# A change to a kernel

A Trainium2 kernel in raw Bass. Each change is traced through the code before it is run; then its result is given, and at the end why.

## The inputs

The reference program's inputs, by name, type and shape:

~~~text
L0_attn_x: float32 [8, 512, 128]
L0_attn_norm_w: float32 [128]
L0_attn_in_proj_w: float32 [772, 128]
L0_attn_conv_w: float32 [256, 1, 4]
L0_attn_conv_b: float32 [256]
L0_attn_A_log: float32 [4]
L0_attn_D: float32 [4]
L0_attn_dt_bias: float32 [4]
L0_attn_out_proj_w: float32 [128, 256]
L0_ffn_Wg: float32 [8, 128]
L0_ffn_W1: float32 [8, 512, 128]
L0_ffn_b1: float32 [8, 512]
L0_ffn_Wo: float32 [128, 256]
L0_ffn_bo: float32 [128]
L1_attn_ln_w: float32 [128]
L1_attn_ln_b: float32 [128]
L1_attn_Wh: float32 [128, 512]
L1_attn_bh: float32 [512]
L1_attn_Wqk: float32 [128, 128]
L1_attn_bqk: float32 [128]
L1_attn_qk_w: float32 [4, 128]
L1_attn_qk_b: float32 [4, 128]
L1_attn_rel_table: float32 [32]
L1_attn_Wout: float32 [256, 128]
L1_attn_bout: float32 [128]
L1_ffn_w_gate: int32 [384, 128]
L1_ffn_w_up: int32 [384, 128]
L1_ffn_w_down: int32 [128, 384]
~~~

## The kernel

This version passes the check below. Parts that the changes do not touch are left out, as marked.

~~~python
import concourse.bass as bass
from concourse import mybir
from contextlib import ExitStack
ALU = mybir.AluOpType
ACT = mybir.ActivationFunctionType
AX = mybir.AxisListType
F32 = mybir.dt.float32
F32R = mybir.dt.float32r
BF16 = mybir.dt.bfloat16
I32 = mybir.dt.int32
U32 = mybir.dt.uint32
P = 128
SEQS, TOK = 8, 512
CH = TOK // P
NT = SEQS * CH
HEADS, HD = 4, 64
INNER = HEADS * HD
EXPERTS, HID = 8, 256
GROUP = 32
FFN = 384
LN_EPS, RMS_EPS, TOP_EPS = 1e-5, 1e-6, 1e-9
# ... lines 22 to 25 left out
GTILES = tuple(2 * n // P + EXPERTS - 1 for n in GCAP)
# ... lines 27 to 37 left out
def build(nc, x_in, vectors, rows, in_wT, W1T, b1, squares, W4, b4, Wff, out):
    ctx = ExitStack()
    with ctx:
        def sb(name, shape, dt=F32):
            return ctx.enter_context(nc.sbuf_tensor(name, shape, dt))
        def sem(name):
            return ctx.enter_context(nc.semaphore(name))
        X = sb("X", [P, SEQS, CH, P])
        RES = sb("RES", [P, SEQS, CH, P])
# ... lines 47 to 49 left out
        def bank(b):
            return ps[:, b, :]
        ident = sb("ident", [P, P])
        identb = sb("identb", [P, P], BF16)
        zero = sb("zero", [P, P])
# ... lines 55 to 68 stand in the diff
        w_in_hi = sb("w_in_hi", [P, 772], F32R)
        w_in_lo = sb("w_in_lo", [P, 772], F32R)
        w_dt = sb("w_dt", [P, 2, HEADS], F32R)
        w1 = RES[:].rearrange("p s c d -> p s (c d)")
        w1_hi = sb("w1_hi", [P, EXPERTS, 512], F32R)
        w1_lo = sb("w1_lo", [P, EXPERTS, 512], F32R)
        columns = sb("columns", [P, 23])
        normw, convb, dskip, lnw, lnb = (columns[:, a:b] for a, b in ((0, 1), (9, 11), (11, 13), (13, 14), (14, 15)))
        convw = columns[:, 1:9].rearrange("p (h k) -> p h k", h=2)
        qkw, qkb = columns[:, 15:19], columns[:, 19:23]
        shared = sb("shared", [P, 296])
        alog, dtb, table = shared[:, 0:4], shared[:, 4:8], shared[0:GROUP, 8:40]
# ... lines 81 to 84 left out
        wg = w4[:, 640:648]
        w4s = sb("w4s", [P, 640])
# ... lines 87 to 94 left out
        Zr = [sb(f"Z{k}", [P, CH, P]) for k in range(4)]
        Z = Zr[0]
        add = sb("add", [P, CH, P])
        z_cols, near, before = w_in[:, 0:TOK], w_in[:, TOK:TOK + P], w_in[:, TOK + P:TOK + 2 * P]
        stats_t = sb("stats_t", [P, CH, 6])
# ... lines 100 to 106 stand in the diff
        x_shift = sb("x_shift", [P, SEQS, CH])
        x_rstd = sb("x_rstd", [P, SEQS, CH])
# ... lines 109 to 115 left out
        pickb = sb("pickb", [P, CH, EXPERTS], BF16)
# ... lines 117 to 123 stand in the diff
        weight = sb("weight", [P, SEQS, CH])
# ... lines 125 to 127 left out
        tile_expert = sb("tile_expert", [1, 2, 48], I32)
        tile_rows = sb("tile_rows", [1, 2, 48], I32)
        z1 = sb("z1", [P, CH, P])
# ... lines 131 to 137 stand in the diff
        g_rows = [nc.dram_tensor(f"g_rows{g}", [GTILES[g] * P, HID], F32, kind="Internal").ap() for g in range(2)]
        early = ExitStack()
        def sb(name, shape, dt=F32):
            return early.enter_context(nc.sbuf_tensor(name, shape, dt))
        XT_hi = sb("XT_hi", [P, SEQS, TOK], F32R)
        XT_lo = sb("XT_lo", [P, SEQS, TOK], F32R)
        NC = NT * HEADS
        dt_t, ecum_t, etail_t, dec_t = (sb(n, [P, SEQS, CH, HEADS]) for n in ("dt_t", "ecum_t", "etail_t", "dec_t"))
        expA = sb("expA", [P, HEADS])
        parts = sb("parts", [P, NT, P], BF16)
# ... lines 148 to 150 left out
        b1r = work[0:1]
# ... lines 152 to 154 left out
        lnb_avg = gz[1][:, 0, 0:P]
# ... lines 156 to 161 left out
        b4r = state[0:1, 0:640]
# ... lines 163 to 176 stand in the diff
        ZT_hi = [sb(f"ZT_hi{k}", [P, TOK], F32R) for k in range(2)]
# ... lines 178 to 199 left out
        x_loaded, w1_loaded, weights_loaded, rel_written, rel_loaded = (
            sem(n) for n in ("x_loaded", "w1_loaded", "weights_loaded", "rel_written", "rel_loaded"))
        consts, fillers = sem("consts"), sem("fillers")
        set_v, set_t, set_a, set_g = sem("set_v"), sem("set_t"), sem("set_a"), sem("set_g")
        parts_written, rows_moved, out_stored = sem("parts_written"), sem("rows_moved"), sem("out_stored")
# ... lines 205 to 215 stand in the diff
                             "wlo_made", "resD_made"))
        xs_made, ladd_made, x_final = sem("xs_made"), sem("ladd_made"), sem("x_final")
        taps_made, conv2_made = sem("A_taps"), sem("A_conv2")
        early_loaded, resA_made = sem("early_loaded"), sem("resA_made")
        proj_made, tap_made, conv_made, bc_made, th_made, xc_made, tz_made, gz_made = (
            sem("A_" + n) for n in ("proj", "tap", "conv", "bc", "th", "xc", "tz", "gz"))
        G_made, T_made, D_made, E_made, M_made, dtx_made, btok_made, wdtx_made = (
            sem("A_" + n) for n in ("G", "T", "D", "E", "M", "dtx", "btok", "wdtx"))
# ... lines 224 to 231 left out
        zvar_made, zpow_made, rvar_made, rpow_made, ln_step = (
            sem(n) for n in ("zvar", "zpow", "rvar", "rpow", "ln_step"))
# ... lines 234 to 246 left out
        NEARLY, NLOADS = 4, 4
# ... lines 248 to 276 left out
        def gseqs(g):
# ... lines 278 to 283 stand in the diff
            else:
# ... lines 285 to 287 left out
        SCATTER_AT = {14: ((0, 0),), 15: ((0, 1),), 16: ((0, 2),), 18: ((0, 3), (1, 0)), 19: ((1, 1),), 20: ((1, 2),),
                      22: ((1, 3), (2, 0)), 23: ((2, 1),), 24: ((2, 2),), 26: ((2, 3), (3, 0)), 27: ((3, 1),),
                      28: ((3, 2), (3, 3)), 30: ((4, 0),), 31: ((4, 1),), 32: ((4, 2), (4, 3)),
                      34: ((5, 0), (5, 1)), 35: ((5, 2), (5, 3)), 38: ((6, 0), (6, 1)), 39: ((6, 2), (6, 3)),
# ... lines 292 to 297 stand in the diff
        MOE_AT = (14, 16, 18, 20, 22, 24, 26, 28, 30, 32, 33, 34)
        @block.sync
        def _(sp):
            def x_pair(j):
                sp.dma_start(X[:].rearrange("p (j two) c d -> p j (two c) d", two=2)[:, j],
                             x_pairs[j].rearrange("(c p) d -> p c d", p=P)).then_inc(x_loaded, 16)
            def w1_pair(j):
                sp.dma_start(w1.rearrange("p (j two) n -> p j two n", two=2)[:, j],
                             w1_pairs[j].rearrange("e p n -> p e n")).then_inc(w1_loaded, 16)
# ... lines 307 to 322 left out
            for dst, src in ((out_weights[:], squares.rearrange("k p n -> p k n")), (w4[:], W4), (b4r[:], b4),
                             (wffn_i, Wff)):
                sp.dma_start(dst, src).then_inc(weights_loaded, 16)
            next_w1(2)
# ... lines 327 to 337 stand in the diff
            sp.wait_ge(fillers, 1)
            for g in range(P // GROUP):
                sp.dma_start(near[GROUP * g:GROUP * (g + 1), GROUP * g:GROUP * (g + 1)],
# ... lines 341 to 379 left out
            for i in range(0, SEQS):
                sp.wait_ge(x_final, i + 1)
                sp.dma_start(out[i].rearrange("(c p) d -> p c d", p=P), X[:, i]).then_inc(out_stored, 16)
            sp.wait_ge(out_stored, 16 * SEQS)
# ... lines 384 to 390 stand in the diff
            pool.memset(zero[:], 0.0).then_inc(set_g, 1)
# ... lines 392 to 419 stand in the diff
                pool.wait_ge(zvar_made, n - SEQS + 1)
                pool.wait_ge(z_made, n * CH)
                pool.tensor_tensor(rstds[:, 0:k], vars_t[:, 0:k], mhalf[:, 0:k], ALU.pow).then_inc(zpow_made, 1)
            def res_power(stage, i):
                pool.wait_ge(rvar_made, RES_AT[stage, i] + 1)
                pool.tensor_tensor(rtemp[:, 0] if stage == 2 else res_rstd[:, i], rvar[:], mhalf[:, 0], ALU.pow)\
# ... lines 426 to 446 left out
            def gate(step, place):
# ... lines 448 to 452 left out
# ... lines 453 to 464 stand in the diff
                    .then_inc(consts, 1)
            pool.memset(counts[:], 0.0).then_inc(consts, 1)
            pool.memset(onesb[:], 1.0).then_inc(consts, 1)
            pool.memset(upto[:], 1.0).then_inc(consts, 1)
            pool.wait_ge(consts, 11)
            pool.affine_select(out=upto[:], in_=upto[:], compare_op=ALU.is_ge, fill=0.0, base=0,
                               pattern=[[1, EXPERTS], [-1, EXPERTS]], channel_multiplier=0).then_inc(consts, 1)
            pool.affine_select(out=earlier[:], in_=onesb[:], compare_op=ALU.is_ge, fill=0.0, base=-1,
                               pattern=[[1, P]], channel_multiplier=-1).then_inc(consts, 1)
# ... lines 474 to 490 stand in the diff
# ... lines 491 to 493 left out
            def decayedA(i, c):
                pool.wait_ge(dtx_made, i * CH + c + 1)
                pool.wait_ge(S_made, i * 3 + c)
                pool.tensor_tensor(wdtx[:].rearrange("p (h d) -> p h d", h=HEADS),
# ... lines 498 to 595 left out
        def _(act):
# ... lines 597 to 601 left out
            def z(stage, i, tiles=range(CH)):
                n = stage * SEQS + i
                if tiles[0] == 0:
                    act.wait_ge(scale_made, n + 1)
# ... lines 606 to 610 left out
                    elif stage == 2 and i < 2:
                        act.wait_ge(z_cols_T, SEQS)
# ... lines 613 to 623 stand in the diff
            def gate(step, place):
                for i, at in gate_at(step):
                    if place == 0 and at in (5, 6):
                        z(1, i, range(2 * at - 10, 2 * at - 8))
                    if place == 0 and at == 7:
                        act.wait_ge(z_cols_T, i + 1)
                        act.wait_ge(logits_made, i)
                        act.activation(z_cols, bank(7), ACT.Copy).then_inc(z_cols_made, 1)
            act.wait_ge(early_loaded, 16 * NEARLY)
            act.activation(expA[:], alog[:], ACT.Exp).then_inc(expA_made, 1)
            act.wait_ge(set_v, 1)
# ... lines 635 to 661 stand in the diff
                act.activation(u[:, half], bank(half), ACT.Identity, bias=convb[:, half:half + 1],
                               scale=convw[:, half, 3:4]).then_inc(tap_made, 1)
                if half == 1:
                    act.wait_ge(conv2_made, i * 3)
                    for k in range(1, 4):
                        act.activation(taps[k - 1], bank(1), ACT.Identity,
                                       scale=convw[:, 1, 3 - k:4 - k]).then_inc(taps_made, 1)
# ... lines 669 to 680 stand in the diff
# ... lines 681 to 867 left out
        def _(dve):
            steps_ln = [0]
            def ln_op(ins):
                steps_ln[0] += 1
                ins.then_inc(ln_step, 1)
            def stats(stage, i):
                bn_stats(stage, i)
                bn_aggr(stage, i)
            def scales(stage, i):
                n = stage * SEQS + i
                dve.wait_ge(zpow_made, n - SEQS + 1)
                dve.wait_ge(z_made, n * CH)
                k = 1 if stage == 2 else 0
                if stage == 3:
                    dve.scalar_tensor_tensor(shift[:], mv[:, :, 0], -1.0, rstds[:, k], ALU.mult, ALU.mult)\
                       .then_inc(scale_made, 1)
                else:
                    ln_op(dve.scalar_tensor_tensor(prod[:], mv[:, :, 0], -1.0, rstds[:, k], ALU.mult, ALU.mult))
                    dve.wait_ge(ln_step, steps_ln[0])
                    dve.tensor_scalar(shift[:], prod[:], 1.0, None, ALU.add).then_inc(scale_made, 1)
                if stage == 2:
                    dve.tensor_copy(x_rstd[:, i], rstds[:, 0]).then_inc(xs_made, 1)
                    dve.scalar_tensor_tensor(x_shift[:, i], mv[:, :, 0], -1.0, rstds[:, 0], ALU.mult, ALU.mult)\
                       .then_inc(xs_made, 1)
            def bn_stats(stage, i):
                n = stage * SEQS + i
                dve.wait_ge(mv_made, n * CH)
                if stage > 0:
                    dve.wait_ge(x_new, n - SEQS + 1)
                for c in range(CH):
                    dve.bn_stats(stats_t[:, c], X[:, i, c]).then_inc(stats_made, 1)
            def bn_aggr(stage, i):
                n = stage * SEQS + i
                dve.wait_ge(stats_made, (n + 1) * CH)
                dve.wait_ge(scale_made, n)
                for c in range(CH):
                    dve.bn_aggr(mv[:, c], stats_t[:, c]).then_inc(mv_made, 1)
                if stage > 0:
                    dve.wait_ge(mv_made, (n + 1) * CH)
                    dve.wait_ge(zpow_made, n - SEQS)
                    ins = dve.tensor_scalar(vars_t[:, 0], mv[:, :, 1], LN_EPS, None, ALU.add)
                    if stage == 2:
                        ins = dve.tensor_scalar(vars_t[:, 1], mv[:, :, 1], 1.0 + LN_EPS, LN_EPS * LN_EPS, ALU.mult, ALU.add)
                    ins.then_inc(zvar_made, 1)
# ... lines 912 to 932 left out
            def lo(stage, i, dst, src):
                dve.wait_ge(hi_made, HI_AT[stage] + i + 1)
                dve.tensor_tensor(dst, bank(5), src.bitcast(F32), ALU.subtract).then_inc(lo_made, 1)
# ... lines 936 to 1083 left out
            def gate(step, place):
                for i, at in gate_at(step):
# ... lines 1086 to 1099 left out
                        x_add(1, i)
# ... lines 1101 to 1137 stand in the diff
                dve.tensor_scalar(shifted[:, 0:16], table[:, 0:16], root, None, ALU.mult).then_inc(shifted_made, 1)
                for k in sorted(set(BUCKETS[16:])):
                    first, many = BUCKETS.index(k), BUCKETS.count(k)
# ... lines 1141 to 1176 stand in the diff
                else:
                    dve.wait_ge(conv_made, i * 3 + k - 1)
# ... lines 1179 to 1206 stand in the diff
                return a.rearrange("p (h d) -> p h d", h=HEADS)
            def byhead(a, i, c):
                return a[:, i, c, :].unsqueeze(2).to_broadcast([P, HEADS, HD])
# ... lines 1210 to 1285 left out
                    stepA(i, c, par, first, last)
# ... lines 1287 to 1292 stand in the diff
            chunk_in(0, 0)
            decayed(0, 0)
            dve.wait_ge(consts, 13)
# ... lines 1296 to 1481 left out
        def _(pe):
# ... lines 1483 to 1487 left out
            def keep_busy(many, b):
                for k in range(many):
                    pe.matmul(bank(b).rearrange("p (k n) -> p k n", k=4), identb[:],
                              identb[:].unsqueeze(1).to_broadcast([P, 4, P]), start=True, stop=True)
# ... lines 1492 to 1499 left out
            def gate(step, place):
                for i, at in gate_at(step):
# ... lines 1502 to 1537 left out
                    if place == 0 and at == 7:
                        pe.wait_ge(z_made, (SEQS + i + 1) * CH)
                        pe.wait_ge(st_made, 3 * min(step // CH + 1, SEQS))
                        pe.wait_ge(z_cols_made, i)
                        for c in range(CH):
                            ins = pe.transpose(bank(7)[:, cols(c)], Zr[i % 4][:, c], ident[:])
                        ins.then_inc(z_cols_T, 1)
            def zt(par, c=None):
                part = slice(0, TOK) if c is None else cols(c)
# ... lines 1547 to 1582 stand in the diff
                        (bc_made, i * 2 + 1), (bc_made, i * 2 + 2)][k]
                if not (k < 2 and isinstance(i, int) and i == 0):
                    pe.wait_ge(*used)
                col = PROJ[k]
                split3(bank(k % 2), (w_in_hi[:, col:col + P], w_in_lo[:, col:col + P]),
                       (XT_hi[:, i, :], XT_lo[:, i, :])).then_inc(proj_made, 1)
            def chunk_in(i, c, par):
                t = i * CH + c
# ... lines 1591 to 1596 stand in the diff
# ... lines 1597 to 1600 left out
                pe.matmul(bank(4), identb[:], far4[:].rearrange("p h i -> p (h i)"), start=True, stop=False)
                pe.matmul(bank(4), parts[:, t, :], headrows_neg[:].rearrange("p h i -> p (h i)"), start=False, stop=False)
# ... lines 1603 to 1621 left out
# ... lines 1622 to 1627 stand in the diff
# ... lines 1628 to 1662 left out
# ... lines 1663 to 1689 stand in the diff
# ... lines 1690 to 1946 left out
~~~

## The check

Each version is built for the chip and then run in the instruction-level simulator with its race detector on. The run must end, and the outputs must be finite and agree with the reference within bounds. A version can fail by a data race, a semaphore race, a deadlock, NaN or inf, wrong values, a read of memory that it has not written, or a refusal by the build. The simulator fills memory that was never written with NaN and refuses most reads of bytes that still belong to an earlier tile.

## Change 1, to the kernel above

~~~diff
--- before.py
+++ after.py
@@ -55,14 +55,14 @@
         onesb = sb("onesb", [P, P], BF16)
         earlier = sb("earlier", [P, P], BF16)
         squares4 = sb("squares4", [P, 4, P])
-        negavg, avgrow, cumneg, allneg = squares4[:, 0], squares4[0:1, 1], squares4[:, 2], squares4[:, 3]
+        centre, avgrow, cumneg, allneg = squares4[:, 0], squares4[0:1, 1], squares4[:, 2], squares4[:, 3]
         lg, top = (squares4[:, 2 * k:2 * k + 2].rearrange("p a (s c e) -> p (a s) c e", s=SEQS // 2, c=CH) for k in range(2))
         far4 = sb("far4", [P, HEADS, P], BF16)
         mhalf = sb("mhalf", [P, 2, CH])
         iota8 = sb("iota8", [P, EXPERTS])
-        tilei = sb("tilei", [P, 64], I32)
+        rowpick = sb("rowpick", [P, 2, CH, EXPERTS])
+        tilei = rowpick[:].rearrange("p k c e -> p (k c e)").bitcast(I32)
         tilef = sb("tilef", [P, 64])
-        iota8i = tilei[:, 0:EXPERTS]
         regions = sb("regions", [P, 2, EXPERTS])
         upto = sb("upto", [P, EXPERTS, EXPERTS])
         w_in = sb("w_in", [P, 772])
@@ -100,7 +100,9 @@
         mv = sb("mv", [P, CH, 2])
         vars_t = sb("vars_t", [P, 2, CH])
         rstds = sb("rstds", [P, 2, CH])
-        negmean = sb("negmean", [P, CH])
+        lndiff = sb("lndiff", [P, 1])
+        rstds0 = sb("rstds0", [P, 2, 2, CH])
+        shift0 = sb("shift0", [P, 2, CH])
         prod = sb("prod", [P, CH])
         shift = sb("shift", [P, CH])
         credit = sb("credit", [1, 5])
@@ -117,7 +119,6 @@
         seqcount = sb("seqcount", [P, EXPERTS])
         counts = sb("counts", [P, SEQS + 1, EXPERTS], BF16)
         rowbase = sb("rowbase", [P, CH, EXPERTS])
-        rowpick = sb("rowpick", [P, 2, CH, EXPERTS])
         dest = sb("dest", [P, SEQS, 2, CH], U32)
         back = sb("back", [P, SEQS, 2, CH], U32)
         second = sb("second", [P, SEQS, CH])
@@ -131,7 +132,6 @@
         rstats_t = sb("rstats_t", [P, CH, 6])
         rmv = sb("rmv", [P, CH, 2])
         rvar = sb("rvar", [P, CH])
-        rnegmean = sb("rnegmean", [P, CH])
         scratch = nc.dram_tensor("rel_scratch", [GROUP * 65], F32, kind="Internal").ap()
         parts_scratch = nc.dram_tensor("parts_scratch", [P * 3 * P], BF16, kind="Internal").ap()
         z_rows = [nc.dram_tensor(f"z_rows{g}", [GROWS[g], P], F32, kind="Internal").ap() for g in range(2)]
@@ -163,14 +163,17 @@
         tails = sb("tails", [P, 8, P])
         ytok = tails[:, 0:4].rearrange("p (k c) d -> p k (c d)", k=2)
         yf = tails[:, 4:8].rearrange("p (k c) d -> p k c d", k=2)
-        sm = tails
+        HALF = NC // 2
+        sm = [tails[:, :, 0:HALF], Zr[3][:].rearrange("p c d -> p (c d)").rearrange("p (k n) -> p k n", k=8)]
         assert NC == P
         dtx = sb("dtx", [P, 2, INNER])
         wdtx = sb("wdtx", [P, INNER])
-        cparts = wdtx[:, 0:3 * NC // 2].bitcast(BF16).rearrange("p (q n) -> p q n", q=3)
+        spare = Zr[2][:].rearrange("p c d -> p (c d)")
+        cparts = [a.bitcast(BF16).rearrange("p (q n) -> p q n", q=3) for a in (wdtx[:, 0:3 * HALF // 2], spare[:, 0:3 * HALF // 2])]
         Edec = sb("Edec", [P, 2, HEADS, P])
         Mdec = Edec
-        cpartsT = Edec[:, 0].rearrange("p h i -> p (h i)")[:, 0:3 * P // 2].bitcast(BF16).rearrange("p (q n) -> p q n", q=3)
+        cpartsT = [a[0:HALF, 0:3 * P // 2].bitcast(BF16).rearrange("p (q n) -> p q n", q=3)
+                   for a in (Edec[:, 0].rearrange("p h i -> p (h i)"), spare[:, P:])]
         early.close()
         def sb(name, shape, dt=F32):
             return ctx.enter_context(nc.sbuf_tensor(name, shape, dt))
@@ -205,11 +208,11 @@
         x_new, stats_made, mv_made, scale_made, z_made = (
             sem(n) for n in ("x_new", "stats_made", "mv_made", "scale_made", "z_made"))
         zT_made, hi_made, lo_made = sem("zT_made"), sem("hi_made"), sem("lo_made")
-        pool_step = sem("pool_step")
+        zvar0_made, zpow0_made, cumexp_made = (sem(n) for n in ("zvar0_made", "zpow0_made", "cumexp_made"))
         resB_made, resB_tile, resC_made, rstats_made, rmv_made = (
             sem(n) for n in ("resB_made", "resB_tile", "resC_made", "rstats_made", "rmv_made"))
-        fold_made, folded, w1hi_made, w1lo_made, dt_made = (
-            sem(n) for n in ("fold_made", "folded", "w1hi_made", "w1lo_made", "dt_made"))
+        fold_made, w1hi_made, w1lo_made, dt_made = (
+            sem(n) for n in ("fold_made", "w1hi_made", "w1lo_made", "dt_made"))
         step_v, step_a = sem("step_v"), sem("step_a")
         expA_made, cum_in_psum, cum_copied, parts_made, partsT_in_psum, shifted_made, wlo_made, resD_made = (
             sem(n) for n in ("expA_made", "cum_in_psum", "cum_copied", "parts_made", "partsT_in_psum", "shifted_made",
@@ -278,6 +281,8 @@
             return slice(g * SPLIT, SPLIT + g * (SEQS - SPLIT))
         def gate_at(step):
             return [(i, step - CH * (i + 1)) for i in range(SEQS)]
+        def partsT_bank(b):
+            return (bank(6)[0:HALF, 0:3 * P // 2], bank(2)[0:HALF, P:P + 3 * P // 2])[b].bitcast(BF16)
         def resB_done(engine, i):
             if i < 3:
                 engine.wait_ge(resB_tile, (i + 1) * CH)
@@ -292,6 +297,7 @@
                       42: ((7, 0), (7, 1)), 43: ((7, 2), (7, 3))}
         GATE_END = CH * SEQS + 13
         H_BANKS = (0, 1, 3, 5)
+        CUM_BANKS = (4, 2)
         MOE_BANKS = (2, 7)
         GATE_BANKS, UP_BANKS = (0, 4, 3), (1, 2, 6)
         EARLY_D = 2
@@ -327,11 +333,14 @@
             next_x(3)
             next_w1(3)
             sp.wait_ge(fillers, 1)
-            sp.wait_ge(parts_made, 6)
-            sp.dma_start(parts_scratch.rearrange("(p q n) -> p q n", q=3, n=P), cpartsT).then_inc(parts_written, 16)
-            sp.wait_ge(parts_written, 16)
-            sp.dma_start(parts[0:3 * HEADS, :, :], parts_scratch.rearrange("(t r n) -> r t n", r=3 * HEADS, n=P))\
-              .then_inc(rows_moved, 16)
+            for b in range(2):
+                half = slice(b * HALF * 3 * P, (b + 1) * HALF * 3 * P)
+                sp.wait_ge(parts_made, 6 * b + 6)
+                sp.dma_start(parts_scratch[half].rearrange("(p q n) -> p q n", q=3, n=P), cpartsT[b])\
+                  .then_inc(parts_written, 16)
+                sp.wait_ge(parts_written, 16 * b + 16)
+                sp.dma_start(parts[0:3 * HEADS, b * NT // 2:(b + 1) * NT // 2, :],
+                             parts_scratch[half].rearrange("(t r n) -> r t n", r=3 * HEADS, n=P)).then_inc(rows_moved, 16)
             sp.wait_ge(shifted_made, 2 + len(set(BUCKETS[16:])))
             sp.dma_start(scratch.rearrange("(p n) -> p n", n=65), shifted[:]).then_inc(rel_written, 16)
             sp.wait_ge(rel_written, 16)
@@ -384,7 +393,7 @@
         @block.gpsimd
         def _(pool):
             pool.memset(ident[:], 0.0).then_inc(set_g, 1)
-            pool.memset(negavg, -1.0 / P).then_inc(set_g, 1)
+            pool.memset(centre, -1.0 / P).then_inc(set_g, 1)
             pool.memset(avgrow, 1.0 / P).then_inc(set_g, 1)
             pool.memset(mhalf[:], -0.5).then_inc(set_g, 1)
             pool.memset(allneg, -1.0).then_inc(set_g, 1)
@@ -392,28 +401,20 @@
             pool.wait_ge(set_g, 6)
             pool.affine_select(out=ident[:], in_=ident[:], compare_op=ALU.not_equal, fill=1.0, base=0,
                                pattern=[[-1, P]], channel_multiplier=1).then_inc(consts, 1)
+            pool.affine_select(out=centre, in_=centre, compare_op=ALU.not_equal, fill=1.0 - 1.0 / P, base=0,
+                               pattern=[[-1, P]], channel_multiplier=1).then_inc(set_g, 1)
             pool.affine_select(out=cumneg, in_=allneg, compare_op=ALU.is_ge, fill=0.0, base=0,
                                pattern=[[1, P]], channel_multiplier=-1).then_inc(consts, 1)
-            pool.iota(tilei[:], pattern=[[1, 64]], base=0, channel_multiplier=0).then_inc(consts, 1)
+            pool.iota(tilei, pattern=[[1, 64]], base=0, channel_multiplier=0).then_inc(consts, 1)
             pool.wait_ge(consts, 3)
-            pool.tensor_copy(tilef[:], tilei[:]).then_inc(consts, 1)
+            pool.tensor_copy(tilef[:], tilei).then_inc(consts, 1)
             pool.tensor_copy(identb[:], ident[:]).then_inc(consts, 1)
-            def scales(i, done):
-                pool.wait_ge(mv_made, (i + 1) * CH)
-                pool.wait_ge(scale_made, i)
-                pool.wait_ge(xs_made, i)
-                m, v = mv[:, :, 0], mv[:, :, 1]
-                pool.tensor_scalar(negmean[:], m, -1.0, None, ALU.mult).then_inc(pool_step, 1)
-                pool.tensor_scalar(vars_t[:, 0], v, LN_EPS, None, ALU.add).then_inc(pool_step, 1)
-                pool.tensor_scalar(vars_t[:, 1], v, 1.0 + RMS_EPS, LN_EPS * RMS_EPS, ALU.mult, ALU.add)\
-                    .then_inc(pool_step, 1)
-                pool.wait_ge(pool_step, done + 3)
-                pool.wait_ge(z_made, i * CH)
-                pool.tensor_tensor(rstds[:], vars_t[:], mhalf[:], ALU.pow).then_inc(pool_step, 1)
-                pool.wait_ge(pool_step, done + 4)
-                pool.tensor_tensor(shift[:], negmean[:], rstds[:, 1], ALU.mult).then_inc(scale_made, 1)
-                pool.tensor_copy(x_rstd[:, i, :], rstds[:, 0]).then_inc(xs_made, 1)
-                return done + 4
+            def power0(i):
+                pool.wait_ge(zvar0_made, i + 1)
+                if i > 1:
+                    pool.wait_ge(xs_made, i - 1)
+                    pool.wait_ge(z_made, (i - 1) * CH)
+                pool.tensor_tensor(rstds0[:, i % 2], vars_t[:], mhalf[:], ALU.pow).then_inc(zpow0_made, 1)
             def power(stage, i):
                 n = stage * SEQS + i
                 k = 2 if stage == 2 else 1
@@ -453,12 +454,12 @@
                 if place == 1:
                     for i, c in SCATTER_AT.get(step, ()):
                         scatter(i, c)
-            done = scales(0, 0)
+            power0(0)
             pool.wait_ge(set_a, 2)
             pool.tensor_tensor(w_dt[:, 1], w_in[:, 768:772], w_dt[:, 0].bitcast(F32), ALU.subtract).then_inc(wlo_made, 1)
             pool.tensor_tensor(w_in_lo[:], w_in[:], w_in_hi[:].bitcast(F32), ALU.subtract).then_inc(wlo_made, 1)
             for i in range(1, SEQS):
-                done = scales(i, done)
+                power0(i)
             pool.tensor_copy(iota8[:], tilef[:, 0:EXPERTS]).then_inc(consts, 1)
             for g in range(2):
                 pool.tensor_scalar(regions[:, g], tilef[:, 0:EXPERTS], float(GCAP[g]), None, ALU.mult)\
@@ -474,17 +475,17 @@
             pool.memset(parts[:].bitcast(F32), 0.0).then_inc(set_g, 1)
             pool.memset(headrows[:], 1.0).then_inc(set_g, 1)
             pool.memset(far4[:], 0.0).then_inc(set_g, 1)
-            pool.wait_ge(set_g, 9)
+            pool.wait_ge(set_g, 10)
             pool.affine_select(out=headrows[:], in_=headrows[:], compare_op=ALU.is_ge, fill=0.0, base=0,
                                pattern=[[-3, HEADS], [0, P]], channel_multiplier=1).then_inc(set_g, 1)
             pool.affine_select(out=far4[:], in_=far4[:], compare_op=ALU.is_ge, fill=FAR, base=0,
                                pattern=[[0, HEADS], [1, P]], channel_multiplier=-1).then_inc(set_g, 1)
-            pool.wait_ge(set_g, 11)
+            pool.wait_ge(set_g, 12)
             pool.affine_select(out=headrows[:], in_=headrows[:], compare_op=ALU.is_ge, fill=0.0, base=2,
                                pattern=[[3, HEADS], [0, P]], channel_multiplier=-1).then_inc(set_g, 1)
-            pool.wait_ge(set_g, 12)
+            pool.wait_ge(set_g, 13)
             pool.tensor_scalar(headrows_neg[:], headrows[:], -1.0, None, ALU.mult).then_inc(set_g, 1)
-            pool.wait_ge(set_g, 13)
+            pool.wait_ge(set_g, 14)
             pool.memset(near, FAR).then_inc(fillers, 1)
             pool.memset(before, 1.0 / GROUP).then_inc(fillers, 1)
             pool.wait_ge(fillers, 2)
@@ -613,11 +614,15 @@
                         act.wait_ge(scattered[i], 2 * CH * 16 * 2)
                     else:
                         act.wait_ge(zT_made, HI_AT[stage] + (i - 1 if stage == 2 else i))
+                if stage == 1 and i == 2:
+                    act.wait_ge(parts_written, 32)
+                if stage == 1 and i == 3:
+                    act.wait_ge(parts_made, 12)
                 dst = Zr[z_ring(stage, i)]
-                k = 1 if stage in (0, 2) else 0
+                rstd, bias = (rstds0[:, i % 2, 1], shift0[:, i % 2]) if stage == 0 else (rstds[:, 1 if stage == 2 else 0], shift[:])
                 for c in tiles:
-                    act.activation(dst[:, c], X[:, i, c], ACT.Identity, bias=shift[:, c:c + 1],
-                                   scale=rstds[:, k, c:c + 1]).then_inc(z_made, 1)
+                    act.activation(dst[:, c], X[:, i, c], ACT.Identity, bias=bias[:, c:c + 1],
+                                   scale=rstd[:, c:c + 1]).then_inc(z_made, 1)
             def input_z(i, c, made):
                 act.activation(z1[:, c], X[:, i, c], ACT.Identity, bias=x_shift[:, i, c:c + 1],
                                scale=x_rstd[:, i, c:c + 1]).then_inc(made, 1)
@@ -635,27 +640,33 @@
             act.activation(w_in_hi[:], w_in[:], ACT.Copy).then_inc(set_a, 1)
             act.activation(w_dt[:, 0], w_in[:, 768:772], ACT.Copy).then_inc(set_a, 1)
             def w1_part(i):
-                act.wait_ge(folded, i + 1)
-                act.activation(w1_hi[:, i, :], w1[:, i, :], ACT.Copy).then_inc(w1hi_made, 1)
-            def stage0(i, par, first=False, last=False):
-                if not first:
+                act.wait_ge(fold_made, i + 1)
+                act.activation(w1_hi[:, i, :], bank(i % 2), ACT.Copy).then_inc(w1hi_made, 1)
+            def dt_exp(b):
+                act.wait_ge(step_v, 17 * b + 2)
+                act.activation(sm[b][:, 1], sm[b][:, 0], ACT.Abs).then_inc(step_a, 1)
+                act.wait_ge(step_a, 2 * b + 1)
+                act.activation(sm[b][:, 2], sm[b][:, 1], ACT.Exp, scale=-1.0).then_inc(step_a, 1)
+            def cum_exp(b):
+                part = slice(b * SEQS // 2, (b + 1) * SEQS // 2)
+                act.wait_ge(cum_copied, 2 * b + 2)
+                for dst, src in ((ecum_t, sm[b][:, 3]), (etail_t, sm[b][:, 4]), (dec_t, bank(CUM_BANKS[b])[:, HALF:2 * HALF])):
+                    act.activation(dst[:, part].rearrange("p s c h -> p (s c h)"), src, ACT.Exp).then_inc(cumexp_made, 1)
+            def stage0(i):
+                if i > 1:
                     act.wait_ge(dt_made, i - 1)
                 hi(0, i, XT_hi[:, i, :])
-                if not last:
+                if i + 1 < SEQS:
                     z(0, i + 1)
+                if i == 4:
+                    dt_exp(0)
+                if i == 6:
+                    cum_exp(0)
                 w1_part(i)
             z(0, 0)
-            for par in range(2):
-                stage0(par, par, first=True)
-            for i in range(2, SEQS - 3, 2):
-                stage0(i, 0)
-                stage0(i + 1, 1)
-            stage0(SEQS - 2, 0)
-            stage0(SEQS - 1, 1, last=True)
-            act.wait_ge(step_v, 2)
-            act.activation(sm[:, 1], sm[:, 0], ACT.Abs).then_inc(step_a, 1)
-            act.wait_ge(step_a, 1)
-            act.activation(sm[:, 2], sm[:, 1], ACT.Exp, scale=-1.0).then_inc(step_a, 1)
+            for i in range(SEQS):
+                stage0(i)
+            dt_exp(1)
             def tapA(i, half):
                 act.wait_ge(proj_made, i * 6 + half + 1)
                 act.wait_ge(xc_made, i * 2)
@@ -669,12 +680,7 @@
             act.wait_ge(set_v, 3)
             for half in range(2):
                 tapA(0, half)
-            def small(a):
-                return a[:].rearrange("p s c h -> p (s c h)")
-            act.wait_ge(cum_copied, 2)
-            act.activation(small(ecum_t), sm[:, 3], ACT.Exp).then_inc(step_a, 1)
-            act.activation(small(etail_t), sm[:, 4], ACT.Exp).then_inc(step_a, 1)
-            act.activation(small(dec_t), bank(4)[:, 0:NC], ACT.Exp).then_inc(step_a, 1)
+            cum_exp(1)
             def tanhA(i, half, par, free):
                 act.wait_ge((conv_made, conv2_made)[half], i * 3 + 3)
                 if free is not None:
@@ -1101,37 +1107,78 @@
                     if place == 2 and at == 3:
                         stats(1, i)
             dve.memset(credit[:, 1:2], 0.0).then_inc(hf_made, DCREDIT)
-            dve.wait_ge(x_loaded, 16)
-            stats(0, 0)
-            dve.wait_ge(early_loaded, 16 * NEARLY)
-            dve.tensor_scalar(w_in[:], w_in[:], normw[:], None, ALU.mult).then_inc(set_v, 1)
-            stats(0, 1)
+            def vars0(i):
+                bn_aggr(0, i)
+                dve.wait_ge(mv_made, (i + 1) * CH)
+                dve.wait_ge(zpow0_made, i)
+                dve.tensor_scalar(vars_t[:, 0], mv[:, :, 1], LN_EPS, None, ALU.add)
+                dve.tensor_scalar(vars_t[:, 1], mv[:, :, 1], 1.0 + RMS_EPS, LN_EPS * RMS_EPS, ALU.mult, ALU.add)\
+                   .then_inc(zvar0_made, 1)
+            def scales0(i):
+                dve.wait_ge(zpow0_made, i + 1)
+                if i > 1:
+                    dve.wait_ge(z_made, (i - 1) * CH)
+                dve.scalar_tensor_tensor(shift0[:, i % 2], mv[:, :, 0], -1.0, rstds0[:, i % 2, 1], ALU.mult, ALU.mult)\
+                   .then_inc(scale_made, 1)
+                dve.tensor_copy(x_rstd[:, i], rstds0[:, i % 2, 0]).then_inc(xs_made, 1)
             def w1lo(i):
                 dve.wait_ge(w1hi_made, i + 1)
-                dve.tensor_tensor(w1_lo[:, i, :], w1[:, i, :], w1_hi[:, i, :].bitcast(F32), ALU.subtract)\
-                   .then_inc(w1lo_made, 1)
-            def stage0(i, par, first=False, last=False):
-                if not last:
-                    if par == 0:
-                        dve.wait_ge(x_loaded, (i + 4) * 8)
-                    stats(0, i + 2)
-                lo(0, i, XT_lo[:, i, :], XT_hi[:, i, :])
-                if not first:
-                    w1lo(i - 1)
-                dve.wait_ge(fold_made, i + 1)
-                dve.tensor_tensor(w1[:, i, :], w1[:, i, :], bank(par), ALU.add).then_inc(folded, 1)
-            stage0(0, 0, first=True)
-            stage0(1, 1)
-            for i in range(2, SEQS - 3, 2):
-                stage0(i, 0)
-                stage0(i + 1, 1)
-            dve.tensor_scalar(convw[:], convw[:], 0.5, None, ALU.mult).then_inc(set_v, 1)
-            dve.tensor_scalar(convb[:], convb[:], 0.5, None, ALU.mult).then_inc(set_v, 1)
+                dve.tensor_tensor(w1_lo[:, i, :], bank(i % 2), w1_hi[:, i, :].bitcast(F32), ALU.subtract).then_inc(w1lo_made, 1)
+            cb = lambda a: a.unsqueeze(1).to_broadcast([P, NT // 2, HEADS])
+            th3 = lambda a: a.rearrange("p (t h) -> p t h", h=HEADS)
+            steps = [0]
+            def step(ins):
+                steps[0] += 1
+                ins.then_inc(step_v, 1)
+                dve.wait_ge(step_v, steps[0])
+            def dt_in(b):
+                dve.wait_ge(dt_made, (b + 1) * SEQS // 2)
+                raw = bank(2 + b)[:, 0:2 * HALF].rearrange("p (t k h) -> p t k h", k=2, h=HEADS)
+                step(dve.tensor_tensor(th3(sm[b][:, 0]), raw[:, :, 0], cb(dtb[:]), ALU.add))
+                step(dve.tensor_tensor(th3(sm[b][:, 0]), th3(sm[b][:, 0]), raw[:, :, 1], ALU.add))
+            def dt_steps(b):
+                m = sm[b]
+                dt = dt_t[:, b * SEQS // 2:(b + 1) * SEQS // 2].rearrange("p s c h -> p (s c h)")
+                dve.wait_ge(step_a, 2 * b + 2)
+                step(dve.tensor_scalar(m[:, 5], m[:, 2], 2.0, None, ALU.add))
+                step(dve.reciprocal(m[:, 6], m[:, 5]))
+                step(dve.tensor_tensor(m[:, 7], m[:, 2], m[:, 6], ALU.mult))
+                step(dve.tensor_tensor(m[:, 5], m[:, 7], m[:, 7], ALU.mult))
+                step(dve.tensor_scalar(m[:, 6], m[:, 5], 1.0 / 15, None, ALU.mult))
+                for k in (13, 11, 9, 7, 5, 3):
+                    step(dve.scalar_tensor_tensor(m[:, 6], m[:, 6], 1.0 / k, m[:, 5], ALU.add, ALU.mult))
+                step(dve.scalar_tensor_tensor(m[:, 6], m[:, 6], 1.0, m[:, 7], ALU.add, ALU.mult))
+                step(dve.tensor_scalar(m[:, 1], m[:, 0], 0.0, None, ALU.max))
+                step(dve.scalar_tensor_tensor(dt, m[:, 6], 2.0, m[:, 1], ALU.mult, ALU.add))
+                dve.wait_ge(expA_made, 1)
+                step(dve.tensor_tensor(th3(m[:, 7]), th3(dt), cb(expA[:]), ALU.mult))
+                assert steps[0] == 17 * (b + 1)
+            def cum_parts(b):
+                m, cum = sm[b], bank(CUM_BANKS[b])
+                done = 6 * b
+                dve.wait_ge(cum_in_psum, 2 * b + 2)
+                dve.tensor_copy(m[:, 3], cum[:, 0:HALF]).then_inc(cum_copied, 1)
+                dve.wait_ge(cum_copied, 2 * b + 1)
+                dve.tensor_tensor(m[:, 4], cum[:, HALF:2 * HALF], m[:, 3], ALU.subtract).then_inc(cum_copied, 1)
+                dve.tensor_copy(cparts[b][:, 0], m[:, 3]).then_inc(parts_made, 1)
+                dve.wait_ge(parts_made, done + 1)
+                dve.tensor_tensor(m[:, 5], m[:, 3], cparts[b][:, 0], ALU.subtract).then_inc(parts_made, 1)
+                dve.wait_ge(parts_made, done + 2)
+                dve.tensor_copy(cparts[b][:, 1], m[:, 5]).then_inc(parts_made, 1)
+                dve.wait_ge(parts_made, done + 3)
+                dve.tensor_tensor(m[:, 6], m[:, 5], cparts[b][:, 1], ALU.subtract).then_inc(parts_made, 1)
+                dve.wait_ge(parts_made, done + 4)
+                dve.tensor_copy(cparts[b][:, 2], m[:, 6]).then_inc(parts_made, 1)
+            def parts_rows(b):
+                dve.wait_ge(partsT_in_psum, b + 1)
+                dve.tensor_copy(cpartsT[b], partsT_bank(b).rearrange("p (q n) -> p q n", q=3)).then_inc(parts_made, 1)
             def other_weights():
                 dve.wait_ge(weights_loaded, 16 * NLOADS)
                 dve.tensor_scalar(out_weights[:, 0:4], out_weights[:, 0:4], 0.5, None, ALU.mult).then_inc(set_v, 1)
                 dve.tensor_scalar(w4s[:], w4[:, 0:640], lnw[:], None, ALU.mult).then_inc(set_v, 1)
-                dve.tensor_scalar(lnb_avg, allneg, lnb[:], -1.0 / P, ALU.mult, ALU.mult).then_inc(set_v, 1)
+                ln_op(dve.tensor_tensor(lndiff[:], lnw[:], lnb[:], ALU.subtract))
+                dve.wait_ge(ln_step, steps_ln[0])
+                dve.tensor_scalar(lnb_avg, allneg, lndiff[:], 1.0 / P, ALU.mult, ALU.mult).then_inc(set_v, 1)
                 dve.memset(shifted[:], 0.0).then_inc(shifted_made, 1)
                 dve.wait_ge(shifted_made, 1)
                 root = float(P) ** 0.5
@@ -1141,36 +1188,43 @@
                     dve.tensor_scalar(shifted[:, first:first + many], table[:, k:k + 1].to_broadcast([GROUP, many]),
                                       root, None, ALU.mult).then_inc(shifted_made, 1)
                 dve.tensor_copy(wffn[:], wffn_i).then_inc(set_v, 1)
+            def stage0(i):
+                if i + 2 < SEQS:
+                    if i % 2 == 0:
+                        dve.wait_ge(x_loaded, (i + 4) * 8)
+                    bn_stats(0, i + 2)
+                if i + 1 < SEQS:
+                    scales0(i + 1)
+                if i + 2 < SEQS:
+                    vars0(i + 2)
+                if i == 6:
+                    dve.tensor_scalar(convw[:], convw[:], 0.5, None, ALU.mult).then_inc(set_v, 1)
+                    dve.tensor_scalar(convb[:], convb[:], 0.5, None, ALU.mult).then_inc(set_v, 1)
+                lo(0, i, XT_lo[:, i, :], XT_hi[:, i, :])
+                if i == 4:
+                    dt_in(0)
+                if i == 5:
+                    dt_steps(0)
+                if i == 6:
+                    cum_parts(0)
+                if i == 7:
+                    parts_rows(0)
+                if i > 0:
+                    w1lo(i - 1)
+            dve.wait_ge(x_loaded, 16)
+            bn_stats(0, 0)
+            vars0(0)
+            dve.wait_ge(early_loaded, 16 * NEARLY)
+            dve.tensor_scalar(w_in[:], w_in[:], normw[:], None, ALU.mult).then_inc(set_v, 1)
+            scales0(0)
+            bn_stats(0, 1)
+            vars0(1)
+            for i in range(SEQS):
+                stage0(i)
+            dt_in(1)
+            w1lo(SEQS - 1)
+            dt_steps(1)
             other_weights()
-            stage0(SEQS - 2, 0, last=True)
-            stage0(SEQS - 1, 1, last=True)
-            w1lo(SEQS - 1)
-            cb = lambda a: a.unsqueeze(1).to_broadcast([P, NT, HEADS])
-            th3 = lambda a: a.rearrange("p (t h) -> p t h", h=HEADS)
-            flat = lambda a: a[:].rearrange("p s c h -> p (s c h)")
-            steps = [0]
-            def step(ins):
-                steps[0] += 1
-                ins.then_inc(step_v, 1)
-                dve.wait_ge(step_v, steps[0])
-            dve.wait_ge(dt_made, SEQS)
-            dt_raw = bank(2)[:, 0:2 * NC].rearrange("p (t k h) -> p t k h", k=2, h=HEADS)
-            step(dve.tensor_tensor(th3(sm[:, 0]), dt_raw[:, :, 0], cb(dtb[:]), ALU.add))
-            step(dve.tensor_tensor(th3(sm[:, 0]), th3(sm[:, 0]), dt_raw[:, :, 1], ALU.add))
-            dve.wait_ge(step_a, 2)
-            step(dve.tensor_scalar(sm[:, 5], sm[:, 2], 2.0, None, ALU.add))
-            step(dve.reciprocal(sm[:, 6], sm[:, 5]))
-            step(dve.tensor_tensor(sm[:, 7], sm[:, 2], sm[:, 6], ALU.mult))
-            step(dve.tensor_tensor(sm[:, 5], sm[:, 7], sm[:, 7], ALU.mult))
-            step(dve.tensor_scalar(sm[:, 6], sm[:, 5], 1.0 / 15, None, ALU.mult))
-            for k in (13, 11, 9, 7, 5, 3):
-                step(dve.scalar_tensor_tensor(sm[:, 6], sm[:, 6], 1.0 / k, sm[:, 5], ALU.add, ALU.mult))
-            step(dve.scalar_tensor_tensor(sm[:, 6], sm[:, 6], 1.0, sm[:, 7], ALU.add, ALU.mult))
-            step(dve.tensor_scalar(sm[:, 1], sm[:, 0], 0.0, None, ALU.max))
-            step(dve.scalar_tensor_tensor(flat(dt_t), sm[:, 6], 2.0, sm[:, 1], ALU.mult, ALU.add))
-            dve.wait_ge(expA_made, 1)
-            step(dve.tensor_tensor(th3(sm[:, 7]), th3(flat(dt_t)), cb(expA[:]), ALU.mult))
-            assert steps[0] == 17
             def convA(i, k):
                 if k == 1:
                     dve.wait_ge(tap_made, i * 2 + 1)
@@ -1179,28 +1233,13 @@
                 dve.scalar_tensor_tensor(u[:, 0, k:], bank(0)[:, 0:TOK - k], convw[:, 0, 3 - k:4 - k],
                                          u[:, 0, k:], ALU.mult, ALU.add).then_inc(conv_made, 1)
             convA(0, 1)
-            dve.wait_ge(cum_in_psum, 2)
-            dve.tensor_copy(sm[:, 3], bank(3)[:, 0:NC]).then_inc(cum_copied, 1)
-            dve.wait_ge(cum_copied, 1)
-            dve.tensor_tensor(sm[:, 4], bank(4)[:, 0:NC], sm[:, 3], ALU.subtract).then_inc(cum_copied, 1)
-            dve.tensor_copy(cparts[:, 0], sm[:, 3]).then_inc(parts_made, 1)
-            dve.wait_ge(parts_made, 1)
-            dve.tensor_tensor(sm[:, 5], sm[:, 3], cparts[:, 0], ALU.subtract).then_inc(parts_made, 1)
-            dve.wait_ge(parts_made, 2)
-            dve.tensor_copy(cparts[:, 1], sm[:, 5]).then_inc(parts_made, 1)
-            dve.wait_ge(parts_made, 3)
-            dve.tensor_tensor(sm[:, 6], sm[:, 5], cparts[:, 1], ALU.subtract).then_inc(parts_made, 1)
-            dve.wait_ge(parts_made, 4)
-            dve.tensor_copy(cparts[:, 2], sm[:, 6]).then_inc(parts_made, 1)
+            cum_parts(1)
             convA(0, 2)
-            dve.wait_ge(partsT_in_psum, 1)
-            dve.tensor_copy(cpartsT, bank(5).bitcast(BF16)[:, 0:3 * P].rearrange("p (q n) -> p q n", q=3))\
-               .then_inc(parts_made, 1)
             def add_biases():
                 dve.wait_ge(set_t, 1)
                 dve.tensor_tensor(w4s[:, 0:512], w4s[:, 0:512], bank(7), ALU.add).then_inc(set_v, 1)
                 dve.tensor_tensor(w4s[:, 512:640], w4s[:, 512:640], bank(6)[:, 0:P], ALU.add).then_inc(set_v, 1)
-                dve.tensor_tensor(wg[:], wg[:], bank(6)[:, P:P + EXPERTS], ALU.add).then_inc(set_v, 1)
+                dve.tensor_copy(wg[:], bank(6)[:, P:P + EXPERTS]).then_inc(set_v, 1)
                 dve.wait_ge(consts, 4)
                 dve.tensor_scalar(tilerow[:], tilef[0:1], float(P * P), None, ALU.mult).then_inc(set_v, 1)
             def heads(a):
@@ -1287,6 +1326,7 @@
             convA(0, 3)
             xcA(0, 0, 0)
             xcA(0, 0, 1)
+            parts_rows(1)
             add_biases()
             gzA(0, 0, 0)
             gzA(0, 0, 1)
@@ -1547,36 +1587,46 @@
                 return ZT_hi[par][:, part], ZT_lo[par][:, part]
             pe.wait_ge(consts, 5)
             keep_busy(22, 6)
-            def stage0(i, par):
-                keep_busy(2, 6)
+            def dt_cum(b):
+                pe.wait_ge(step_v, 17 * (b + 1))
+                cum = bank(CUM_BANKS[b])
+                pe.matmul(cum[:, 0:HALF], cumneg, sm[b][:, 7], start=True, stop=True).then_inc(cum_in_psum, 1)
+                pe.matmul(cum[:, HALF:2 * HALF], allneg, sm[b][:, 7], start=True, stop=True).then_inc(cum_in_psum, 1)
+            def parts_T(b):
+                pe.wait_ge(parts_made, 6 * b + 5)
+                for q in range(3):
+                    ins = pe.transpose(partsT_bank(b)[:, q * P:(q + 1) * P], cparts[b][:, q], identb[:])
+                ins.then_inc(partsT_in_psum, 1)
+            def stage0(i):
                 zT(0, i)
-                pe.wait_ge(w1_loaded, (i + 2) * 8 if par == 0 else (i + 1) * 8)
+                pe.wait_ge(w1_loaded, (i // 2 + 1) * 16)
                 pe.wait_ge(early_loaded, 16 * NEARLY)
-                pe.wait_ge(folded, max(i - 1, 0) if isinstance(i, int) else i - 1)
-                pe.matmul(bank(par), negavg, w1[:, i, :], start=True, stop=False)
-                pe.matmul(bank(par), avgrow, b1r[:, i, :], start=False, stop=True).then_inc(fold_made, 1)
-                keep_busy(3, 6)
+                if i > 1:
+                    pe.wait_ge(w1lo_made, i - 1)
+                pe.matmul(bank(i % 2), centre, w1[:, i, :], start=True, stop=False)
+                pe.matmul(bank(i % 2), avgrow, b1r[:, i, :], start=False, stop=True).then_inc(fold_made, 1)
+                if i == 6:
+                    dt_cum(0)
+                if i == 7:
+                    parts_T(0)
                 pe.wait_ge(lo_made, i + 1)
                 pe.wait_ge(wlo_made, 2)
                 for c in range(CH):
-                    dst = bank(2)[:, 0:2 * NC].rearrange("p (s c r) -> p s c r", s=SEQS, c=CH)[:, i, c]
+                    dst = bank(2 + i // 4)[:, 0:2 * HALF].rearrange("p (s c r) -> p s c r", s=SEQS // 2, c=CH)[:, i % 4, c]
                     zh, zl = XT_hi[:, i, cols(c)], XT_lo[:, i, cols(c)]
                     pe.matmul(dst[:, 0:2 * HEADS], zh, w_dt[:].rearrange("p k h -> p (k h)"), start=True, stop=False,
                               skip_group_check=True)
                     ins = pe.matmul(dst[:, 0:HEADS], zl, w_dt[:, 0], start=False, stop=True, skip_group_check=True)
                 ins.then_inc(dt_made, 1)
-            for par in range(2):
-                stage0(par, par)
-            for i in range(2, SEQS - 1, 2):
-                stage0(i, 0)
-                stage0(i + 1, 1)
+            for i in range(SEQS):
+                stage0(i)
             def bias_products():
                 pe.wait_ge(set_v, 6)
+                pe.wait_ge(parts_made, 6)
                 for dst, part in ((bank(7), slice(0, 512)), (bank(6)[:, 0:P], slice(512, 640))):
                     pe.matmul(dst, lnb_avg, w4[:, part], start=True, stop=False)
-                    pe.matmul(dst, avgrow, b4r[:, part], start=False, stop=False)
-                    pe.matmul(dst, negavg, w4s[:, part], start=False, stop=True)
-                pe.matmul(bank(6)[:, P:P + EXPERTS], negavg, wg[:], start=True, stop=True).then_inc(set_t, 1)
+                    pe.matmul(dst, avgrow, b4r[:, part], start=False, stop=True)
+                pe.matmul(bank(6)[:, P:P + EXPERTS], centre, wg[:], start=True, stop=True).then_inc(set_t, 1)
             PROJ = [256, 384, 512, 640, 0, 128]
             def projA(i, k):
                 used = [(gz_made, i * 2 - 1), (gz_made, i * 2), (conv_made, i * 3 + 3), (taps_made, i * 3 + 3),
@@ -1591,6 +1641,11 @@
                 if c == 0:
                     pe.wait_ge(xc_made, i * 2 + 2)
                     pe.wait_ge(bc_made, i * 2 + 1)
+                    if i == 0:
+                        pe.wait_ge(step_v, 17 + 2)
+                        pe.wait_ge(cumexp_made, 3)
+                    if i == SEQS // 2:
+                        pe.wait_ge(rows_moved, 32)
                 pe.wait_ge(dtx_made, t)
                 for half in range(2):
                     ins = pe.transpose(bank(3)[:, cols(half)], xc[par][:, half, cols(c)], ident[:])
@@ -1622,6 +1677,8 @@
             def yT_A(t, c):
                 pe.wait_ge(y_made, t + 1)
                 pe.wait_ge(yf_made, 2 * t)
+                if t == 0:
+                    pe.wait_ge(parts_made, 12)
                 for half in range(2):
                     ins = pe.transpose(bank(2)[:, cols(half)], ytok[:, c % 2, cols(half)], ident[:])
                 ins.then_inc(YT_made, 1)
@@ -1663,27 +1720,19 @@
             def stageA(i, par, first=False, last=False):
                 for c in range(CH):
                     stepA(i, c, par, first, last)
-            pe.wait_ge(folded, SEQS)
-            pe.wait_ge(lo_made, 1)
+            pe.wait_ge(w1lo_made, SEQS)
             projA(0, 0)
             projA(0, 1)
-            bias_products()
-            keep_busy(10, 3)
-            pe.wait_ge(step_v, 17)
-            pe.matmul(bank(3)[:, 0:NC], cumneg, sm[:, 7], start=True, stop=True).then_inc(cum_in_psum, 1)
-            pe.matmul(bank(4)[:, 0:NC], allneg, sm[:, 7], start=True, stop=True).then_inc(cum_in_psum, 1)
-            pe.wait_ge(parts_made, 5)
-            pe.wait_ge(lo_made, SEQS)
-            for q in range(3):
-                ins = pe.transpose(bank(5).bitcast(BF16)[:, q * P:(q + 1) * P], cparts[:, q], identb[:])
-            ins.then_inc(partsT_in_psum, 1)
+            dt_cum(1)
             for k in range(2, 6):
                 projA(0, k)
-            pe.wait_ge(parts_made, 6)
+            pe.wait_ge(lo_made, SEQS)
             pairsA(0, 0)
+            pe.wait_ge(cumexp_made, 6)
+            parts_T(1)
+            bias_products()
             pe.wait_ge(rows_moved, 16)
             pe.wait_ge(fillers, 1)
-            pe.wait_ge(step_a, 5)
             chunk_in(0, 0, 0)
             pe.wait_ge(set_v, 10)
             pe.wait_ge(consts, 13)
~~~

### Trace

1. The diff, in order.
 - `negavg` becomes `centre`; `tilei` becomes a view of `rowpick`; `negmean` and `rnegmean` go; `lndiff`, `rstds0` and `shift0` come.
 - `sm`, `cparts` and `cpartsT` become two halves over `tails`/`Zr[3]`, `wdtx`/`Zr[2]` and `Edec`/`Zr[2]`.
 - Semaphores `zvar0_made`, `zpow0_made` and `cumexp_made` come; `folded` and `pool_step` go.
 - SP moves the parts in two halves over `parts_written` and `rows_moved`.
 - Pool: `centre` select, `power0`, `set_g` counts up by one.
 - ACT: waits for ring slots 2 and 3, `dt_exp`, `cum_exp`, and `w1_part` reading PSUM.
 - DVE: `vars0`, `scales0`, split dt chain, `cum_parts`, `parts_rows`, new `lnb_avg`, and `wg` by copy.
 - PE: `centre` fold in banks 0/1, dt in banks 2/3, cum in banks 4/2, transposed parts in banks 6/2, `bias_products` later.

2. `centre` holds -1/128 with 127/128 on the diagonal, so the fold gives w1 minus its column mean plus b1/128, which is the old in-place sum. `lnb_avg` is `allneg` times `lndiff`/P, so (lnb-lnw)/P; times w4 this equals the old lnb/P term plus the mean of w4s. `wg` becomes centre times wg, and its copy follows `set_t`. The algebra holds.

3. Is `centre` ready for PE? PE waits `consts` 5, and the fifth increment needs `identb`, issued after the select on Pool. Each Q7 core runs its share in order, so a later instruction's completion covers the select. `set_g`: 6 memsets, 7 the select, 10 after three memsets, then 12, 13, 14. The printed waits match.

4. Stage-0 norm. DVE `vars0(0)`: `zvar0_made` 1; Pool `power0(0)`: `zpow0_made` 1; `scales0(0)`: `scale_made` 1. For i=4, `power0` waits `xs_made` 3 and `z_made` 12, so slot 0's users for i=2 are done; `scales0(4)` also waits `z_made` 12. For i=7, `bn_aggr` waits `scale_made` 7, supplied by `scales0(6)` earlier in DVE trip 5. `vars_t` is rewritten only after `zpow0_made` i. Nothing is overwritten early and no cycle appears.

5. Fold banks. PE trip 2 waits `w1lo_made` 1, so bank 0 has been read by ACT (`w1hi_made` precedes w1lo) and DVE. Trip 7 waits 6, given at the end of DVE trip 6. `projA(0, 0)` waits 8. Closed.

6. dt chain. `step_v` is 2 after `dt_in(0)`, 17 after `dt_steps(0)` (2+5+6+4), then 19 and 34. `step_a` is 2 and 4. ACT trip 4 waits `step_v` 2, which DVE gives after `lo(0, 4)`, whose `hi` ACT issued earlier in that trip. PE trip 6 waits 17, given in DVE trip 5. PE trip 7 waits `parts_made` 5, given in DVE trip 6 after `cum_in_psum` 2. DVE trip 7 then reads bank 6 with `partsT_in_psum` 1, issued by PE before its `lo_made` 8 wait. No cycle in stage 0.

7. Second half. `dt_in(1)` waits `dt_made` 8, so stage 0's transposes are over before `Zr[3]` or `Zr[2]` is written. `dt_cum(1)` writes bank 2 columns 0 to 127 after `step_v` 34, long past the reads of raw half 0. `parts_T(1)` takes columns 128 to 319 after `cumexp_made` 6, which follows `cum_copied` 4. `yT_A` waits `parts_made` 12 before bank 2 is reused; `chunk_in` waits 19 for bank 3 and `cumexp_made` for bank 4. `bias_products` waits `parts_made` 6 for bank 6. Bank use closes; the body of `pairsA` is left out.

8. Do stage-1 z tiles overwrite `Zr[2]` and `Zr[3]` too soon? `act.wait_ge(parts_written, 32)` covers the DMA that reads `cpartsT[1]`, and `parts_made` 12 covers sm[1]. The `z_ring` lines are left out, but the guards fit a ring of four.

9. Shapes: HALF is 64, so a half is 64·3·128 = 24576 elements, equal to 16·12·128 read back as t, r, n. The two halves fill 49152. `sm[1]` is 8·64 = 512 columns, exactly `Zr[3]`. `set_v` is 6 after `lnb_avg`, 7 after `wffn`, 10 after `wg`, as the waits expect.

10. SP's two trips. b=0: wait `parts_made` 6, write scratch, wait `parts_written` 16, then a DMA into `parts` with `.then_inc(rows_moved, 16)`. b=1: wait `parts_made` 12, write scratch, wait `parts_written` 32, then a second DMA with `.then_inc(rows_moved, 16)`. `parts_written` has each write waited for before the next is issued. Is `rows_moved` handled so? No line on SP waits `rows_moved` 16 between the two DMAs.

11. Could another engine order them? The second DMA needs `parts_made` 12, from `parts_rows(1)`, which needs `partsT_in_psum` 2, from PE's `parts_T(1)`. PE's `pe.wait_ge(rows_moved, 16)` stands after `parts_T(1)` and `bias_products()`. So everything the second DMA depends on lies before the wait, and none of it waits for `rows_moved`. `parts_made` 12 follows `parts_T(0)` and DVE work only, and `parts_written` 32 concerns the scratch writes.

12. Consequence: the second row DMA may be issued while PE waits for 16, with nothing having waited for the first one's `rows_moved` 16. The Trainium skill states that a DMA's semaphore rises by separate engine completions, that completion on one issuing queue is not FIFO, and that two DMAs in flight sharing one semaphore can satisfy a wait before the first has landed. So no wait ties the 16 to the first half's increments. The later wait for 32 is a full total and is sound.

13. Remaining: SP now sends `shifted` after `parts_made` 12; the lines that wait for `rel_loaded` are left out, and no printed line makes parts half 1 depend on it. `other_weights` and `lndiff` are ordered by `ln_step`.

14. Weighing: the banks, rings, counts and algebra close. The one open place is `rows_moved`: two DMAs' increments, not ordered with each other, and a wait at the intermediate 16. In practice the first transfer probably lands well before, so values would likely be right, but a detector that works from ordering should report it on every schedule. The forecast is a semaphore race at PE's wait for 16; the residual chance of passing rests on the detector treating same-queue DMAs as ordered.

Verdict before the run: it fails with a semaphore race (chance of passing: 33 in 100).

### Result

The version failed with a semaphore race.

~~~text
SemaphoreRace: SP (I-82) increments semaphore 112:rows_moved from 16 to 32 and is not ordered after PE (I-6805)'s wait for it >= 16, which can be met by SP (I-78) (incremented it to 16) and also by this update: on hardware the wait may pass after either.
~~~

## Trying a fix

Steps 10 to 12 found it: SP's I-78 and I-82 are the two `rows_moved` DMAs, unordered with each other, and I-6805 is PE's wait for 16. SP must wait for the first DMA's 16 before issuing the second, keeping both halves and PE's early start.

~~~diff
--- before.py
+++ after.py
@@ -340,4 +340,5 @@
                   .then_inc(parts_written, 16)
                 sp.wait_ge(parts_written, 16 * b + 16)
+                sp.wait_ge(rows_moved, 16 * b)
                 sp.dma_start(parts[0:3 * HEADS, b * NT // 2:(b + 1) * NT // 2, :],
                              parts_scratch[half].rearrange("(t r n) -> r t n", r=3 * HEADS, n=P)).then_inc(rows_moved, 16)
~~~

For b=0 the new wait asks for 0 and passes at once; for b=1 it asks for 16, so the second DMA's increments follow those that PE's wait counts. The first row DMA depends on nothing that SP does later, so no cycle comes. The patch adds no space and moves no count. The remaining risk is a fault in left-out lines that this report hid, such as the reuse of `Zr[2]` or `Zr[3]`; a pass is more likely. Chance of passing: 82 in 100.

The patched version passed the check.

The run confirms that the one added wait clears the report and brings no deadlock; the patched version was not run on a chip. It cures the fault, since the second row DMA is issued only after the first one's 16 was waited for. "SP must wait" is too strong: a semaphore for each half, named also in PE's two waits, would serve.

## Why change 1 failed

The deciding rule lies behind the message: an increment that is ordered neither after PE's wait nor after the increments which that wait counts may also meet it; the Trainium skill's page on DMA warns of such sharing, since a transfer's 16 comes from up to 16 engines that finish independently, so two transfers in flight on one semaphore can fill a count before the first has landed. Before the change one DMA incremented `rows_moved`.

The trace in hindsight. The forecast of the trace was right, and steps 10 to 12 decided it. The doubt in step 14, whether the detector treats same-queue DMAs as ordered, is settled as far as this case needs: it does not order the increments of two DMAs because one queue issued both. Step 10's reading that `parts_written` is safe, each write being waited for before the next, agrees with the pass: the patched version leaves those lines alone.

Step 2 has a sign wrong: `lnb_avg` times w4 is the old lnb/P term minus the mean of w4s, which is what the old `negavg` product gave, so its conclusion holds. Step 11 is wrong that `parts_made` 12 follows `parts_T(0)` and DVE work only: as its own earlier sentence says, it follows `parts_T(1)`, and through `cumexp_made` 6 ACT's work too; none of these waits for `rows_moved`, so the finding stands. The counts in step 6 recount correctly. Step 7 leaves `pairsA` open and step 8 rests on the unprinted `z_ring`; the patched version touches neither and passed.

To carry over. When several DMAs raise one semaphore, as when one DMA is split, and a consumer waits for an intermediate total, check that each later DMA is issued only after that wait or after the earlier DMA's completion was waited for.
